# A change to a kernel

A Trainium2 kernel in raw Bass. Each change is traced through the code before it is run; then its result is given, and at the end why.

## The inputs

From the reference program:

~~~python
kernel_name = 'mk_macaron_d2_jaxref_r8_506da8'
~~~

The reference program's inputs, by name, type and shape:

~~~text
L0_attn_x: float32 [8, 512, 128]
L0_attn_W_in: float32 [512, 128]
L0_attn_conv_w: float32 [256, 4]
L0_attn_conv_b: float32 [256]
L0_attn_W_xproj: float32 [40, 256]
L0_attn_W_dt: float32 [256, 8]
L0_attn_b_dt: float32 [256]
L0_attn_A_log: float32 [256, 16]
L0_attn_D_skip: float32 [256]
L0_attn_W_out: float32 [128, 256]
L0_ffn_Wr: float32 [128, 8]
L0_ffn_W1: float32 [8, 128, 192]
L0_ffn_W2: float32 [8, 192, 128]
L0_ffn_W3: float32 [8, 128, 192]
L1_attn_Wq: float32 [128, 128]
L1_attn_bq: float32 [128]
L1_attn_Wk: float32 [128, 128]
L1_attn_bk: float32 [128]
L1_attn_Wv: float32 [128, 128]
L1_attn_bv: float32 [128]
L1_ffn_router_w: float32 [8, 128]
L1_ffn_experts_bias: float32 [8]
L1_ffn_w1: float32 [8, 128, 256]
L1_ffn_w3: float32 [8, 128, 256]
L1_ffn_w2: float32 [8, 256, 128]
L1_ffn_sw1: float32 [1, 128, 256]
L1_ffn_sw3: float32 [1, 128, 256]
L1_ffn_sw2: float32 [1, 256, 128]
~~~

## The kernel

This version passes the check below. Parts that the changes do not touch are left out, as marked.

~~~python
import concourse.bass as bass
from concourse import mybir
from contextlib import ExitStack
import numpy as np
BATCH, SEQ, DIM = 8, 512, 128
P = 128
TILES = SEQ // P
INNER, HALVES, STATES, TAPS, RANK = 256, 2, 16, 4, 8
EXPERTS = 8
HID0, HID1 = 192, 256
BLOCKS0 = EXPERTS * HID0 // P
BLOCKS1 = (EXPERTS + 1) * HID1 // P
GATES = EXPERTS + 1
PARTS = 3
REAL, IMAG = DIM // 2 + 1, DIM // 2 - 1
LN_EPS, MAG_EPS = 1e-5, 1e-8
COL, _at = {}, 0
for _name, _w in (("r0", EXPERTS), ("r1", EXPERTS), ("up0", BLOCKS0 * P), ("gate0", BLOCKS0 * P),
                  ("down0", BLOCKS0 * P), ("in", 2 * INNER), ("up1", BLOCKS1 * P),
                  ("gate1", BLOCKS1 * P), ("down1", BLOCKS1 * P)):
    COL[_name], _at = _at, _at + _w
SPLIT_COLS = _at
CHUNKS = 8
CHUNK = SPLIT_COLS // CHUNKS
CALLS = {0: dict(layer=0, xin="xb", xout="xc", set=0), 1: dict(layer=1, xin="xe", xout="xe", set=1),
         2: dict(layer=1, xin="xc", xout="xc", set=0), 3: dict(layer=0, xin="xl", xout="xa", set=1)}
MIXER_SET = 2
BLOCKS = (BLOCKS0, BLOCKS1)
HG, RING, LAG = 2, 3, 2
UNITS = HALVES * STATES
DECAY_RING, SCAN_RING = 8, 5
def selector_at(layer, k):
    if layer == 1:
        return k // 2 * P
    pair, r = divmod(k, 3)
    return (2 * pair * P, 2 * pair * P + P // 2, (2 * pair + 1) * P)[r]
class Step:
    def __init__(self, kind, c=None, k=None, n=None, t=None, src=None, set=None, layer=None):
        self.kind, self.c, self.k, self.n, self.t = kind, c, k, n, t
        self.src, self.set, self.layer = src, set, layer
        self.x_misc = self.x_mb = 0
def prep_steps(c):
    about = dict(src=CALLS[c]["xin"], set=CALLS[c]["set"], layer=CALLS[c]["layer"])
    return [Step(k, **about) for k in ("ln_a", "ln_b", "ln_c", "rt_a", "rt_b", "rt_c")]
def mamba_steps():
    about = dict(src="xa", set=MIXER_SET)
    m = [Step(k, **about) for k in ("ln_a", "ln_b", "ln_c")]
    m += [Step(k) for k in ("m_in", "m_conv", "m_xp", "m_bc", "m_dt", "m_sp")]
    for n in range(STATES + 2):
        if n % 2 == 0 and n < STATES:
            m.append(Step("m_exp", n=n))
        m += [Step("m_even", n=n), Step("m_odd", n=n)]
    return m + [Step(k) for k in ("m_z", "m_gate", "m_out")]
def attn_steps():
    about = dict(src="xc", set=MIXER_SET)
    return [Step(k, **about) for k in ("ln_a", "ln_b", "ln_c")] + \
        [Step("a_f", t=t) for t in range(TILES)] + \
        [Step(k) for k in ("a_mag", "a_kv", "a_cum", "a_o", "a_t", "a_i")]
def segment_steps(calls, mamba, attn, prep_next):
    steps = []
    mixer = mamba_steps() if mamba else []
    late = (attn_steps() if attn else []) + (prep_steps(0) if prep_next else [])
    before_3 = sum(BLOCKS[CALLS[c]["layer"]] for c in calls if c != 3)
    mixer_slots = before_3 + 1 if before_3 else BLOCKS0
    slot, pending = 0, None
    if calls and calls[0] != 0:
        steps += prep_steps(calls[0])
    for j, c in enumerate(calls):
        layer = CALLS[c]["layer"]
        blocks = BLOCKS[layer]
        follow = calls[j + 1] if j + 1 < len(calls) else None
        waits = follow is not None and CALLS[follow]["xin"] == CALLS[c]["xout"]
        chain = prep_steps(follow) if follow is not None and not waits else []
        for k in range(blocks):
            steps.append(Step("up", c=c, k=k))
            steps.append(Step("cb", c=c, k=k))
            if k >= 1:
                steps.append(Step("ac", c=c, k=k - 1))
            if k >= LAG:
                steps.append(Step("down", c=c, k=k - LAG))
            if k == 1 and pending is not None:
                steps.append(Step("yt", c=pending))
                pending = None
            if chain and k >= 3:
                steps.append(chain.pop(0))
            if mixer:
                for _ in range(-(-len(mixer) // max(1, mixer_slots - slot))):
                    steps.append(mixer.pop(0))
            elif c == 3 and late and k >= 2:
                for _ in range(-(-len(late) // max(1, blocks - k))):
                    steps.append(late.pop(0))
            slot += 1
        steps.append(Step("ac", c=c, k=blocks - 1))
        steps += [Step("down", c=c, k=k) for k in range(blocks - LAG, blocks)]
        steps += chain
        steps.append(Step("ye", c=c))
        pending = c
        if waits:
            steps.append(Step("yt", c=c))
            pending = None
            steps += prep_steps(follow)
    if pending is not None:
        steps.append(Step("yt", c=pending))
    return number(steps + mixer + late, calls)
def number(steps, calls):
    misc = mb = mc = blocks = 0
    has_out = 1 in calls
    first, scaled, x_at, c_at, x_by = {}, {}, {}, {}, {}
    nos = {}
    for s in steps:
        s.misc, s.mb, s.mc, s.has_out = misc, mb, mc, has_out
        kind = s.kind
        s.no = nos.get(kind, 0)
        nos[kind] = s.no + 1
        if s.c is not None:
            s.layer, s.set = CALLS[s.c]["layer"], CALLS[s.c]["set"]
            s.nth = calls.index(s.c)
            if kind == "up" and s.k == 0:
                first[s.c] = blocks
            s.b = first[s.c] + (s.k if s.k is not None else BLOCKS[s.layer])
            blocks += kind == "up"
        if kind == "cb":
            scaled[s.b] = misc + 1
        if kind == "ac":
            s.scaled = scaled[s.b]
        if kind == "ln_a":
            assert nos["ln_a"] - nos.get("ln_c", 0) <= 2
            s.x_misc, s.x_mb = x_by.get(s.src, (0, 0))
        if kind in ("ln_b", "ln_c"):
            assert [t.src for t in steps if t.kind == kind][s.no] == \
                [t.src for t in steps if t.kind == "ln_a"][s.no]
        if kind == "ln_c":
            x_at[s.set] = misc + 1
        if kind == "rt_c":
            c_at[s.set] = misc + 1
        if kind in ("up", "rt_a"):
            s.x_at = x_at.get(s.set, 0)
        if kind in ("m_in", "m_z", "a_f"):
            s.x_at = x_at[MIXER_SET]
        if kind == "cb":
            s.c_at = c_at.get(s.set, 0)
        if kind == "yt":
            s.xin, s.xout = CALLS[s.c]["xin"], CALLS[s.c]["xout"]
            s.x_misc, s.x_mb = x_by.get(s.xin, (0, 0))
            x_by[s.xout] = (misc + 1, 0)
        if kind in ("m_out", "a_i"):
            s.xin, s.xout = ("xa", "xb") if kind == "m_out" else ("xc", "xe")
            s.x_misc, s.x_mb = x_by.get(s.xin, (0, 0))
            x_by[s.xout] = (0, mb + 1)
        misc += kind in ("ln_c", "rt_a", "rt_c", "cb", "yt")
        mb += kind in ("m_in", "m_z", "m_dt", "m_xp", "m_out", "a_cum", "a_i") or \
            (kind == "m_even" and s.n < STATES) or (kind == "a_f" and s.t % 2 == 0)
        mc += kind in ("m_in", "m_z", "m_dt", "a_t") or \
            (kind == "m_odd" and 1 <= s.n <= STATES) or (kind == "a_f" and s.t % 2 == 1)
    return steps
def macaron_kernel(nc, x_dram, split_dram, proj_dram, xproj_dram, wdt_dram, wout_dram, vec_dram,
                   bias_dram, const_dram, identb_dram, sel_dram, selbc_dram, out_dram):
    f32, r32, bf16, u32 = mybir.dt.float32, mybir.dt.float32r, mybir.dt.bfloat16, mybir.dt.uint32
    ALU, ACT = mybir.AluOpType, mybir.ActivationFunctionType
    ctx = ExitStack()
    with ctx:
        def sb(name, shape, dt=f32):
            return ctx.enter_context(nc.sbuf_tensor(name, shape, dt))
        def bank(name):
            return ctx.enter_context(nc.psum_tensor(name, [P, SEQ], f32))
# ... lines 166 to 172 left out
        conv_w, a_log = vec[:, :, 0:TAPS], vec[:, :, TAPS:TAPS + STATES]
# ... lines 174 to 183 left out
        X = {n: sb(n, [P, TILES, DIM]) for n in ("xl", "xa", "xb", "xc", "xe")}
# ... lines 185 to 189 left out
        xt_hi, xt_lo = sb("xt_hi", [P, 3, SEQ], r32), sb("xt_lo", [P, 3, SEQ], r32)
# ... lines 191 to 201 left out
        val = sb("val", [P, RING, SEQ])
        act_hi, act_lo = sb("act_hi", [P, RING, SEQ], r32), sb("act_lo", [P, RING, SEQ], r32)
# ... lines 204 to 218 left out
        x_in = decay_flat[:, 0:HALVES * (TAPS - 1 + SEQ)].rearrange("p (h t) -> p h t", h=HALVES)
        conv = [decay_flat[:, j * wide:(j + 1) * wide].rearrange("p (h t) -> p h t", h=HALVES)
                for j in (2, 3)]
# ... lines 222 to 227 left out
        def piece(flat, at, *dims):
            n = int(np.prod(dims))
            ap = flat[:, at:at + n]
            if len(dims) == 2:
                return ap.rearrange("p (a b) -> p a b", a=dims[0])
            return ap.rearrange("p (a b c) -> p a b c", a=dims[0], b=dims[1])
# ... lines 234 to 242 left out
        h_ps = [bank(f"h_ps{j}") for j in range(HG)]
        g_ps = [bank(f"g_ps{j}") for j in range(HG)]
        y_ps, misc, m_b, m_c = bank("y_ps"), bank("misc"), bank("m_b"), bank("m_c")
        misc_bf = misc[:, :].bitcast(bf16)
        (h_full, g_full, silu_done, act_done, hi_done, lo_done, down_done, y_copied,
         misc_full, misc_free, mb_full, mb_free, mc_full, mc_free, ln_stats, ln_rstd, ln_xn,
         ln_hi, gap_ready, th_ready, comb_ready, xl_loaded, xe_final, out_stored,
         pad_zeroed, conv_done, u_ready, dtlo_ready, bc_copied, bc_hi, bc_rest_ready, bc_mid_ready,
# ... lines 251 to 253 left out
         pool_chain, arrived) = of_segment = [ctx.enter_context(nc.semaphore(name)) for name in (
            "h_full", "g_full", "silu_done", "act_done", "hi_done", "lo_done", "down_done",
            "y_copied", "misc_full", "misc_free", "mb_full", "mb_free", "mc_full",
            "mc_free", "ln_stats", "ln_rstd", "ln_xn", "ln_hi", "gap_ready", "th_ready",
            "comb_ready", "xl_loaded", "xe_final", "out_stored", "pad_zeroed", "conv_done",
# ... lines 259 to 263 left out
        go_sync, go_act, go_dve, go_pe = go = [ctx.enter_context(nc.semaphore(f"go_{e}"))
                                               for e in ("sync", "act", "dve", "pe")]
        w_loaded = [ctx.enter_context(nc.semaphore(f"w_loaded{j}")) for j in range(2)]
        small_loaded = ctx.enter_context(nc.semaphore("small_loaded"))
        block = ctx.enter_context(nc.Block())
        class Count:
            def __init__(self):
                self.n = 0
            def up(self):
                self.n += 1
                return self.n
        def preloaded(i):
            return isinstance(i, int) and i == -1
        def steps_of(i):
            calls = [c for c, on in ((0, 1 <= i <= BATCH), (1, 2 <= i <= BATCH + 1),
                                     (2, 1 <= i <= BATCH), (3, -1 <= i <= BATCH - 2)) if on]
            mamba = 0 <= i < BATCH
            return segment_steps(calls, mamba, 1 <= i <= BATCH, mamba)
        LOOP_FROM, LOOP_TO = 2, BATCH - 1
        def run(e, segment):
            for i in (-1, 0, 1):
                segment(i, steps_of(i))
            full = steps_of(LOOP_FROM)
            with e.Fori(LOOP_FROM, LOOP_TO) as i:
                segment(i, full)
            for i in range(LOOP_TO, BATCH + 2):
                segment(i, steps_of(i))
# ... lines 291 to 296 left out
        def _(sp):
# ... lines 298 to 309 left out
            def segment(i, steps):
                kinds = {(s.kind, s.c) for s in steps}
                if ("up", 3) in kinds and not preloaded(i):
                    sp.dma_start(X["xl"][:, :, :],
                                 x_dram[i + 1].rearrange("(t p) d -> p t d", p=P)) \
                        .then_inc(xl_loaded, 16)
                    sp.wait_ge(xl_loaded, 16)
                if ("yt", 1) in kinds:
                    sp.wait_ge(xe_final, 1)
                    sp.dma_start(out_dram[i - 2].rearrange("(t p) d -> p t d", p=P),
                                 X["xe"][:, :, :]).then_inc(out_stored, 16)
                    sp.wait_ge(out_stored, 16)
                sp.drain()
                sp.sem_inc(arrived, 1)
                sp.wait_ge(go_sync, 1)
                sp.sem_clear(go_sync)
            run(sp, segment)
        @block.tensor
        def _(pe):
            def mm3(out, w, x, first, last):
                nc.tensor.matmul(out, w[0], x[0], start=first, stop=False)
                nc.tensor.matmul(out, w[0], x[1], start=False, stop=False)
                return nc.tensor.matmul(out, w[1], x[0], start=False, stop=last)
            def weights(name, k, width=P):
                c = COL[name] + k * width
                return w_hi[:, c:c + width], w_lo[:, c:c + width]
# ... lines 336 to 348 left out
            def segment(i, steps):
                for s in steps:
# ... lines 351 to 389 left out
                    elif k == "up":
                        xs = xt_hi[:, s.set, :], xt_lo[:, s.set, :]
                        if s.k == 0:
                            if s.x_at > 0:
                                pe.wait_ge(misc_free, s.x_at)
                        if s.b - HG + 1 > 0:
                            pe.wait_ge(silu_done, s.b - HG + 1)
                        mm3(h_ps[s.b % HG][:, :], weights(f"up{s.layer}", s.k), xs, True, True) \
                            .then_inc(h_full, 1)
                        if s.b - HG + 1 > 0:
                            pe.wait_ge(act_done, s.b - HG + 1)
                        mm3(g_ps[s.b % HG][:, :], weights(f"gate{s.layer}", s.k), xs, True, True) \
                            .then_inc(g_full, 1)
                    elif k == "down":
                        if s.k == 0:
                            if s.nth > 0:
                                pe.wait_ge(y_copied, s.nth)
                        pe.wait_ge(lo_done, s.b + 1)
# ... lines 408 to 503 left out
        def _(act):
# ... lines 505 to 518 left out
            def segment(i, steps):
                for s in steps:
# ... lines 521 to 529 left out
                    elif k == "rt_c":
                        act.wait_ge(misc_full, s.misc + 1)
                        nc.scalar.activation(comb_t[:, s.set, :], misc_bf[0:PARTS * GATES, 0:SEQ],
                                             ACT.Copy).then_inc(misc_free, 1)
                    elif k == "up":
                        act.wait_ge(h_full, s.b + 1)
                        if s.b - RING + 1 > 0:
                            act.wait_ge(lo_done, s.b - RING + 1)
# ... lines 538 to 561 left out
                    elif k == "m_conv":
                        for h in range(HALVES):
                            act.wait_ge(conv_done, h + 1)
# ... lines 565 to 574 left out
                    elif k == "m_bc":
                        act.wait_ge(bc_copied, 1)
                        if s.mb > 0:
                            act.wait_ge(mb_free, s.mb)
                        nc.scalar.activation(bc3[0:STATES, :, :], bc, ACT.Copy).then_inc(bc_hi, 1)
                        act.wait_ge(bc_rest_ready, 1)
                        nc.scalar.activation(bc_mid, bc_rest, ACT.Copy).then_inc(bc_mid_ready, 1)
                        act.wait_ge(bc_mid_ready, 1)
                        nc.scalar.activation(bc3[32:32 + STATES, :, :], bc_mid, ACT.Copy) \
                            .then_inc(bc_parts, 1)
                    elif k == "m_sp":
# ... lines 586 to 590 left out
                        act.wait_ge(dtu_ready, 1)
# ... lines 592 to 594 left out
                    elif k == "m_exp":
                        act.wait_ge(dt_ready, 1)
                        act.wait_ge(dtu_ready, 1)
                        for unit in range(2 * s.n, 2 * s.n + 2 * HALVES):
# ... lines 599 to 610 left out
                    elif k == "a_mag":
# ... lines 612 to 616 left out
                        act.wait_ge(power_ready, 1)
# ... lines 618 to 628 left out
        def _(dve):
# ... lines 630 to 653 left out
            def segment(i, steps):
                count = Count()
                for s in steps:
                    k = s.kind
                    if k == "ln_a":
# ... lines 659 to 662 left out
                        if s.src == "xl" and not preloaded(i):
                            dve.wait_ge(xl_loaded, 16)
                        if s.no - 1 > 0:
                            dve.wait_ge(ln_rstd, s.no - 1)
# ... lines 667 to 739 left out
                    elif k == "ac":
# ... lines 741 to 744 left out
                        tt(val[:, r, :], val[:, r, :], g_ps[s.b % HG][:, :], ALU.mult) \
                            .then_inc(act_done, 1)
                    elif k == "yt":
                        if s.x_misc:
# ... lines 749 to 753 left out
                        dve.wait_ge(misc_full, s.misc + 1)
# ... lines 755 to 757 left out
                        if s.c == 1:
                            dve.wait_ge(misc_free, s.misc + 1)
                            dve.sem_inc(xe_final, 1)
                    elif k == "m_conv":
                        dve.wait_ge(pad_zeroed, 1)
                        if s.mb > 0:
                            dve.wait_ge(mb_free, s.mb)
                        if s.mc > 0:
                            dve.wait_ge(mc_free, s.mc)
                        for j in range(TAPS):
                            for h in range(HALVES):
                                src, dst = conv[(j + 1) % 2][:, h, :], conv[j % 2][:, h, :]
                                if j == 0:
                                    ts(dst, x_in[:, h, j:j + SEQ], conv_w[:, h, j:j + 1], None,
                                       ALU.mult).then_inc(dve_chain, 1)
                                    count.up()
                                    continue
                                if count.n - (1 if j < TAPS - 1 or h == 0 else 0) > 0:
                                    dve.wait_ge(dve_chain, count.n - (1 if j < TAPS - 1 or h == 0 else 0))
                                ins = stt(dst, x_in[:, h, j:j + SEQ], conv_w[:, h, j:j + 1], src,
                                          ALU.mult, ALU.add)
                                if j < TAPS - 1:
                                    ins.then_inc(dve_chain, 1)
                                    count.up()
                                else:
                                    ins.then_inc(conv_done, 1)
                    elif k == "m_bc":
# ... lines 785 to 787 left out
                        dve.wait_ge(bc_mid_ready, 1)
# ... lines 789 to 791 left out
                    elif k == "m_sp":
# ... lines 793 to 798 left out
                        dve.wait_ge(log_ready, 1)
# ... lines 800 to 818 left out
                    elif k in ("m_out", "a_i"):
# ... lines 820 to 823 left out
                        if k == "a_i" and s.has_out:
                            dve.wait_ge(out_stored, 16)
# ... lines 826 to 835 left out
                    elif k == "a_mag":
# ... lines 837 to 878 left out
        def _(pool):
            tt = nc.gpsimd.tensor_tensor
            def meet_all():
                pool.drain()
                pool.wait_ge(arrived, len(go))
                for sem in of_segment:
                    pool.sem_clear(sem)
                for sem in go:
                    pool.sem_inc(sem, 1)
            meet_all()
            def segment(i, steps):
                count = Count()
                def drive(s, unit):
                    n, h = divmod(unit, HALVES)
                    if s.mb + (s.kind == "m_even") > 0:
                        pool.wait_ge(mb_free, s.mb + (s.kind == "m_even"))
                    if unit - SCAN_RING + 1 > 0:
                        pool.wait_ge(y_added, unit - SCAN_RING + 1)
                    tt(scan[:, unit % SCAN_RING, :], dtu[:, h, :], b_sb[:, n % 2, :], ALU.mult) \
                        .then_inc(drive_ready, 1)
                for s in steps:
# ... lines 900 to 907 left out
                    elif k == "ac":
                        pool.wait_ge(hi_done, s.b + 1)
                        r = s.b % RING
                        tt(act_lo[:, r, :], val[:, r, :], act_hi[:, r, :].bitcast(f32), ALU.subtract) \
                            .then_inc(lo_done, 1)
                    elif k == "m_in":
                        nc.gpsimd.memset(x_in[:, :, 0:TAPS - 1], 0.0).then_inc(pad_zeroed, 1)
                    elif k == "m_sp":
# ... lines 916 to 946 left out
                    elif k == "a_mag":
# ... lines 948 to 951 left out
                        pool.wait_ge(mag_ready, 1)
# ... lines 953 to 959 left out
def kernel(**inputs):
# ... lines 961 to 964 left out
    def rows(w):
        n = w.shape[0] // P
        return w.reshape(n, P, -1).transpose(1, 0, 2).reshape(P, -1)
    def halves(v):
        return v.reshape(HALVES, P, -1).transpose(1, 0, 2)
    def ups(w):
        return w.transpose(1, 0, 2).reshape(DIM, -1)
    def with_shared(w, sw):
        return _np.concatenate([a["L1_ffn_" + w], a["L1_ffn_" + sw]], axis=0)
# ... lines 974 to 992 left out
    const = _np.concatenate([_np.eye(P), _np.triu(_np.ones((P, P))), idft, _np.ones((P, P)),
                             _np.tile(_np.arange(EXPERTS), (P, 1))], axis=1).astype(_np.float32)
# ... lines 995 to 1010 left out
    args = [nc.dram_tensor(name, v.shape, mybir.dt.from_np(v.dtype), kind="ExternalInput").ap()
            for name, v in arrays.items()]
    out = nc.dram_tensor("out_dram", (BATCH, SEQ, DIM), mybir.dt.float32, kind="ExternalOutput").ap()
# ... lines 1014 to 1017 left out
~~~

## The check

Each version is built for the chip and then run in the instruction-level simulator with its race detector on. The run must end, and the outputs must be finite and agree with the reference within bounds. A version can fail by a data race, a semaphore race, a deadlock, NaN or inf, wrong values, a read of memory that it has not written, or a refusal by the build. The simulator fills memory that was never written with NaN and refuses most reads of bytes that still belong to an earlier tile.

## Change 1, to the kernel above

~~~diff
--- before.py
+++ after.py
@@ -23,10 +23,12 @@
 CHUNKS = 8
 CHUNK = SPLIT_COLS // CHUNKS
 CALLS = {0: dict(layer=0, xin="xb", xout="xc", set=0), 1: dict(layer=1, xin="xe", xout="xe", set=1),
-         2: dict(layer=1, xin="xc", xout="xc", set=0), 3: dict(layer=0, xin="xl", xout="xa", set=1)}
+         2: dict(layer=1, xin="xc", xout="xc", set=0), 3: dict(layer=0, xin="xl", xout="xl", set=1)}
 MIXER_SET = 2
 BLOCKS = (BLOCKS0, BLOCKS1)
 HG, RING, LAG = 2, 3, 2
+EXP_STATES = 2
+MIXER_EXTRA = 2
 UNITS = HALVES * STATES
 DECAY_RING, SCAN_RING = 8, 5
 def selector_at(layer, k):
@@ -35,8 +37,9 @@
     pair, r = divmod(k, 3)
     return (2 * pair * P, 2 * pair * P + P // 2, (2 * pair + 1) * P)[r]
 class Step:
-    def __init__(self, kind, c=None, k=None, n=None, t=None, src=None, set=None, layer=None):
-        self.kind, self.c, self.k, self.n, self.t = kind, c, k, n, t
+    def __init__(self, kind, c=None, k=None, n=None, t=None, b=None, src=None,
+                 set=None, layer=None):
+        self.kind, self.c, self.k, self.n, self.t, self.b = kind, c, k, n, t, b
         self.src, self.set, self.layer = src, set, layer
         self.x_misc = self.x_mb = 0
 def prep_steps(c):
@@ -44,10 +47,11 @@
     return [Step(k, **about) for k in ("ln_a", "ln_b", "ln_c", "rt_a", "rt_b", "rt_c")]
 def mamba_steps():
     about = dict(src="xa", set=MIXER_SET)
-    m = [Step(k, **about) for k in ("ln_a", "ln_b", "ln_c")]
-    m += [Step(k) for k in ("m_in", "m_conv", "m_xp", "m_bc", "m_dt", "m_sp")]
+    m = [Step(k, **about) for k in ("ln_a", "ln_b", "ln_c")] + [Step("m_in")]
+    m += [Step("m_conv", t=t) for t in range(TAPS)]
+    m += [Step(k) for k in ("m_xp", "m_bc", "m_bc2", "m_dt", "m_sp", "m_sp2", "m_sp3")]
     for n in range(STATES + 2):
-        if n % 2 == 0 and n < STATES:
+        if n % EXP_STATES == 0 and n < STATES:
             m.append(Step("m_exp", n=n))
         m += [Step("m_even", n=n), Step("m_odd", n=n)]
     return m + [Step(k) for k in ("m_z", "m_gate", "m_out")]
@@ -55,70 +59,100 @@
     about = dict(src="xc", set=MIXER_SET)
     return [Step(k, **about) for k in ("ln_a", "ln_b", "ln_c")] + \
         [Step("a_f", t=t) for t in range(TILES)] + \
-        [Step(k) for k in ("a_mag", "a_kv", "a_cum", "a_o", "a_t", "a_i")]
-def segment_steps(calls, mamba, attn, prep_next):
-    steps = []
+        [Step(k) for k in ("a_pow", "a_mag", "a_rec", "a_kv", "a_cum", "a_o", "a_t", "a_i")]
+def segment_steps(calls, mamba, attn, next_xa):
+    blocks = [(c, k) for c in calls for k in range(BLOCKS[CALLS[c]["layer"]])]
+    steps, due = [], []
     mixer = mamba_steps() if mamba else []
-    late = (attn_steps() if attn else []) + (prep_steps(0) if prep_next else [])
-    before_3 = sum(BLOCKS[CALLS[c]["layer"]] for c in calls if c != 3)
-    mixer_slots = before_3 + 1 if before_3 else BLOCKS0
-    slot, pending = 0, None
-    if calls and calls[0] != 0:
-        steps += prep_steps(calls[0])
-    for j, c in enumerate(calls):
-        layer = CALLS[c]["layer"]
-        blocks = BLOCKS[layer]
-        follow = calls[j + 1] if j + 1 < len(calls) else None
-        waits = follow is not None and CALLS[follow]["xin"] == CALLS[c]["xout"]
-        chain = prep_steps(follow) if follow is not None and not waits else []
-        for k in range(blocks):
-            steps.append(Step("up", c=c, k=k))
-            steps.append(Step("cb", c=c, k=k))
-            if k >= 1:
-                steps.append(Step("ac", c=c, k=k - 1))
-            if k >= LAG:
-                steps.append(Step("down", c=c, k=k - LAG))
-            if k == 1 and pending is not None:
-                steps.append(Step("yt", c=pending))
-                pending = None
-            if chain and k >= 3:
-                steps.append(chain.pop(0))
-            if mixer:
-                for _ in range(-(-len(mixer) // max(1, mixer_slots - slot))):
-                    steps.append(mixer.pop(0))
-            elif c == 3 and late and k >= 2:
-                for _ in range(-(-len(late) // max(1, blocks - k))):
-                    steps.append(late.pop(0))
-            slot += 1
-        steps.append(Step("ac", c=c, k=blocks - 1))
-        steps += [Step("down", c=c, k=k) for k in range(blocks - LAG, blocks)]
-        steps += chain
-        steps.append(Step("ye", c=c))
-        pending = c
-        if waits:
-            steps.append(Step("yt", c=c))
-            pending = None
-            steps += prep_steps(follow)
-    if pending is not None:
-        steps.append(Step("yt", c=pending))
-    return number(steps + mixer + late, calls)
+    late = (prep_steps(0) if mamba else []) + (attn_steps() if attn else [])
+    last = 1 if len(calls) > 1 and 1 in calls else None
+    mixer_slots = sum(c != last for c, _ in blocks) + MIXER_EXTRA * (last == 1)
+    steps += [Step("x_e")] if calls[0] == 1 else []
+    steps += prep_steps(calls[0]) if calls[0] != 0 else []
+    chain, opened = [], set()
+    def follows(j):
+        at = calls.index(blocks[j][0]) + 1
+        if at == len(calls) or CALLS[calls[at]]["xin"] == CALLS[blocks[j][0]]["xout"]:
+            return None
+        return calls[at]
+    def step(kind, j):
+        c, k = blocks[j]
+        return Step(kind, c=c, k=k, b=j)
+    def tail(j):
+        if j - 2 >= done[0]:
+            done[0] = j - 1
+            steps.append(step("down", j - 2))
+            c, k = blocks[j - 2]
+            if k == BLOCKS[CALLS[c]["layer"]] - 1:
+                due.append(Step("ye", c=c, b=j - 1))
+                due.append(Step("yt", c=c, b=j - 1))
+    done = [0]
+    for j, (c, k) in enumerate(blocks):
+        if due:
+            steps.append(due.pop(0))
+        if j >= 1 and (j - 1) not in opened:
+            steps.append(step("ac", j - 1))
+        if ("uh", j) not in opened:
+            steps.append(step("uh", j))
+        ahead = j + 1 < len(blocks) and (blocks[j + 1][0] == c or follows(j) is not None)
+        if ahead:
+            if blocks[j + 1][0] != c:
+                steps += chain
+                chain = []
+            steps.append(step("uh", j + 1))
+            opened.add(("uh", j + 1))
+        steps.append(step("ug", j))
+        steps.append(step("cb", j))
+        if j >= 1 and (j - 1) not in opened:
+            steps.append(step("lo", j - 1))
+        tail(j)
+        if k == 0:
+            chain = prep_steps(follows(j)) if follows(j) is not None else []
+        if j == 4 and 1 in calls[1:]:
+            steps.append(Step("x_e"))
+        if chain and k >= 4:
+            steps.append(chain.pop(0))
+        if mixer:
+            for _ in range(-(-len(mixer) // max(1, mixer_slots - j))):
+                steps.append(mixer.pop(0))
+        elif c == last and late and k >= 4:
+            for _ in range(-(-len(late) // max(1, BLOCKS[CALLS[c]["layer"]] - k))):
+                steps.append(late.pop(0))
+        if not ahead:
+            opened.add(j)
+            steps += [step("ac", j), step("lo", j)]
+            tail(j + 1)
+            tail(j + 2)
+            steps += due
+            due = []
+            if j + 1 < len(blocks):
+                steps += prep_steps(blocks[j + 1][0])
+    steps += mixer + late
+    if next_xa:
+        steps.append(Step("x_a"))
+    return number(steps, calls)
+def lo_on_dve(b):
+    return b % 3 == 2
 def number(steps, calls):
-    misc = mb = mc = blocks = 0
-    has_out = 1 in calls
-    first, scaled, x_at, c_at, x_by = {}, {}, {}, {}, {}
+    misc = mb = mc = 0
+    los, lo_at, scaled, x_at, c_at, x_by = [0, 0], {}, {}, {}, {}, {}
     nos = {}
     for s in steps:
-        s.misc, s.mb, s.mc, s.has_out = misc, mb, mc, has_out
+        s.misc, s.mb, s.mc = misc, mb, mc
         kind = s.kind
         s.no = nos.get(kind, 0)
         nos[kind] = s.no + 1
         if s.c is not None:
             s.layer, s.set = CALLS[s.c]["layer"], CALLS[s.c]["set"]
             s.nth = calls.index(s.c)
-            if kind == "up" and s.k == 0:
-                first[s.c] = blocks
-            s.b = first[s.c] + (s.k if s.k is not None else BLOCKS[s.layer])
-            blocks += kind == "up"
+        if kind == "lo":
+            by_dve = lo_on_dve(s.b)
+            los[by_dve] += 1
+            lo_at[s.b] = by_dve, los[by_dve]
+        if kind == "down":
+            s.lo_dve, s.lo_at = lo_at[s.b]
+        if kind == "uh" and s.b >= RING:
+            s.lo_dve, s.lo_at = lo_at[s.b - RING]
         if kind == "cb":
             scaled[s.b] = misc + 1
         if kind == "ac":
@@ -133,18 +167,20 @@
             x_at[s.set] = misc + 1
         if kind == "rt_c":
             c_at[s.set] = misc + 1
-        if kind in ("up", "rt_a"):
+        if kind in ("uh", "ug", "rt_a"):
             s.x_at = x_at.get(s.set, 0)
         if kind in ("m_in", "m_z", "a_f"):
             s.x_at = x_at[MIXER_SET]
         if kind == "cb":
             s.c_at = c_at.get(s.set, 0)
+        if kind == "x_a":
+            s.x_misc, s.x_mb = x_by["xl"]
         if kind == "yt":
             s.xin, s.xout = CALLS[s.c]["xin"], CALLS[s.c]["xout"]
             s.x_misc, s.x_mb = x_by.get(s.xin, (0, 0))
             x_by[s.xout] = (misc + 1, 0)
         if kind in ("m_out", "a_i"):
-            s.xin, s.xout = ("xa", "xb") if kind == "m_out" else ("xc", "xe")
+            s.xin, s.xout = ("xa", "xb") if kind == "m_out" else ("xc", "xc")
             s.x_misc, s.x_mb = x_by.get(s.xin, (0, 0))
             x_by[s.xout] = (0, mb + 1)
         misc += kind in ("ln_c", "rt_a", "rt_c", "cb", "yt")
@@ -244,18 +280,18 @@
         g_ps = [bank(f"g_ps{j}") for j in range(HG)]
         y_ps, misc, m_b, m_c = bank("y_ps"), bank("misc"), bank("m_b"), bank("m_c")
         misc_bf = misc[:, :].bitcast(bf16)
-        (h_full, g_full, silu_done, act_done, hi_done, lo_done, down_done, y_copied,
+        (h_full, g_full, silu_done, act_done, hi_done, lo_done, lo_by_dve, lo_by_pool, down_done, y_copied,
          misc_full, misc_free, mb_full, mb_free, mc_full, mc_free, ln_stats, ln_rstd, ln_xn,
-         ln_hi, gap_ready, th_ready, comb_ready, xl_loaded, xe_final, out_stored,
-         pad_zeroed, conv_done, u_ready, dtlo_ready, bc_copied, bc_hi, bc_rest_ready, bc_mid_ready,
+         ln_hi, gap_ready, th_ready, comb_ready, xl_loaded, xe_final, xe_ready, out_stored,
+         pad_zeroed, tap_done, u_ready, dtlo_ready, bc_copied, bc_hi, bc_rest_ready, bc_mid_ready,
          bc_ready, bc_parts, negabs_ready, log_ready, dt_ready, dtu_ready, y_started,
          decay_ready, drive_ready, scan_done, hc_even, y_added, yz_ready, sq_ready,
          power_ready, mag_ready, mags_ready, kv_ready, out_spec_ready, dve_chain, act_chain,
          pool_chain, arrived) = of_segment = [ctx.enter_context(nc.semaphore(name)) for name in (
-            "h_full", "g_full", "silu_done", "act_done", "hi_done", "lo_done", "down_done",
+            "h_full", "g_full", "silu_done", "act_done", "hi_done", "lo_done", "lo_by_dve", "lo_by_pool", "down_done",
             "y_copied", "misc_full", "misc_free", "mb_full", "mb_free", "mc_full",
             "mc_free", "ln_stats", "ln_rstd", "ln_xn", "ln_hi", "gap_ready", "th_ready",
-            "comb_ready", "xl_loaded", "xe_final", "out_stored", "pad_zeroed", "conv_done",
+            "comb_ready", "xl_loaded", "xe_final", "xe_ready", "out_stored", "pad_zeroed", "tap_done",
             "u_ready", "dtlo_ready", "bc_copied", "bc_hi", "bc_rest_ready", "bc_mid_ready", "bc_ready",
             "bc_parts", "negabs_ready", "log_ready", "dt_ready", "dtu_ready", "y_started",
             "decay_ready", "drive_ready", "scan_done", "hc_even", "y_added", "yz_ready",
@@ -275,13 +311,12 @@
         def preloaded(i):
             return isinstance(i, int) and i == -1
         def steps_of(i):
-            calls = [c for c, on in ((0, 1 <= i <= BATCH), (1, 2 <= i <= BATCH + 1),
-                                     (2, 1 <= i <= BATCH), (3, -1 <= i <= BATCH - 2)) if on]
-            mamba = 0 <= i < BATCH
-            return segment_steps(calls, mamba, 1 <= i <= BATCH, mamba)
-        LOOP_FROM, LOOP_TO = 2, BATCH - 1
+            calls = [c for c, on in ((0, 1 <= i <= BATCH), (3, -1 <= i <= BATCH - 2),
+                                     (2, 1 <= i <= BATCH), (1, 2 <= i <= BATCH + 1)) if on]
+            return segment_steps(calls, 0 <= i < BATCH, 1 <= i <= BATCH, 3 in calls)
+        LOOP_FROM, LOOP_TO = 3, BATCH - 1
         def run(e, segment):
-            for i in (-1, 0, 1):
+            for i in range(-1, LOOP_FROM):
                 segment(i, steps_of(i))
             full = steps_of(LOOP_FROM)
             with e.Fori(LOOP_FROM, LOOP_TO) as i:
@@ -309,16 +344,21 @@
             sp.sem_clear(go_sync)
             def segment(i, steps):
                 kinds = {(s.kind, s.c) for s in steps}
-                if ("up", 3) in kinds and not preloaded(i):
+                if ("ug", 3) in kinds and not preloaded(i):
                     sp.dma_start(X["xl"][:, :, :],
                                  x_dram[i + 1].rearrange("(t p) d -> p t d", p=P)) \
                         .then_inc(xl_loaded, 16)
-                    sp.wait_ge(xl_loaded, 16)
-                if ("yt", 1) in kinds:
-                    sp.wait_ge(xe_final, 1)
-                    sp.dma_start(out_dram[i - 2].rearrange("(t p) d -> p t d", p=P),
+                if not isinstance(i, int) or i >= 3:
+                    sp.dma_start(out_dram[i - 3].rearrange("(t p) d -> p t d", p=P),
                                  X["xe"][:, :, :]).then_inc(out_stored, 16)
                     sp.wait_ge(out_stored, 16)
+                if ("ug", 3) in kinds and not preloaded(i):
+                    sp.wait_ge(xl_loaded, 16)
+                if isinstance(i, int) and i == BATCH + 1:
+                    sp.wait_ge(xe_final, 1)
+                    sp.dma_start(out_dram[BATCH - 1].rearrange("(t p) d -> p t d", p=P),
+                                 X["xe"][:, :, :]).then_inc(out_stored, 16)
+                    sp.wait_ge(out_stored, 32)
                 sp.drain()
                 sp.sem_inc(arrived, 1)
                 sp.wait_ge(go_sync, 1)
@@ -387,24 +427,25 @@
                             ins = nc.tensor.matmul(misc[:, :], sel[:, at:at + P], comb_t[:, s.set, :],
                                                    start=True, stop=True)
                         ins.then_inc(misc_full, 1)
-                    elif k == "up":
-                        xs = xt_hi[:, s.set, :], xt_lo[:, s.set, :]
-                        if s.k == 0:
-                            if s.x_at > 0:
-                                pe.wait_ge(misc_free, s.x_at)
-                        if s.b - HG + 1 > 0:
+                    elif k == "uh":
+                        if s.k == 0 and s.x_at > 0:
+                            pe.wait_ge(misc_free, s.x_at)
+                        if s.b >= HG:
                             pe.wait_ge(silu_done, s.b - HG + 1)
-                        mm3(h_ps[s.b % HG][:, :], weights(f"up{s.layer}", s.k), xs, True, True) \
-                            .then_inc(h_full, 1)
-                        if s.b - HG + 1 > 0:
+                        mm3(h_ps[s.b % HG][:, :], weights(f"up{s.layer}", s.k),
+                            (xt_hi[:, s.set, :], xt_lo[:, s.set, :]), True, True).then_inc(h_full, 1)
+                    elif k == "ug":
+                        if s.b >= HG:
                             pe.wait_ge(act_done, s.b - HG + 1)
-                        mm3(g_ps[s.b % HG][:, :], weights(f"gate{s.layer}", s.k), xs, True, True) \
-                            .then_inc(g_full, 1)
+                        mm3(g_ps[s.b % HG][:, :], weights(f"gate{s.layer}", s.k),
+                            (xt_hi[:, s.set, :], xt_lo[:, s.set, :]), True, True).then_inc(g_full, 1)
                     elif k == "down":
-                        if s.k == 0:
-                            if s.nth > 0:
-                                pe.wait_ge(y_copied, s.nth)
-                        pe.wait_ge(lo_done, s.b + 1)
+                        if s.k == 0 and s.nth > 0:
+                            pe.wait_ge(y_copied, s.nth)
+                        if s.lo_dve:
+                            pe.wait_ge(lo_by_dve, s.lo_at)
+                        else:
+                            pe.wait_ge(lo_by_pool, s.lo_at)
                         mm3(y_ps[:, :], weights(f"down{s.layer}", s.k),
                             (act_hi[:, s.b % RING, :], act_lo[:, s.b % RING, :]),
                             s.k == 0, s.k == BLOCKS[s.layer] - 1).then_inc(down_done, 1)
@@ -531,10 +572,13 @@
                         act.wait_ge(misc_full, s.misc + 1)
                         nc.scalar.activation(comb_t[:, s.set, :], misc_bf[0:PARTS * GATES, 0:SEQ],
                                              ACT.Copy).then_inc(misc_free, 1)
-                    elif k == "up":
+                    elif k == "uh":
                         act.wait_ge(h_full, s.b + 1)
-                        if s.b - RING + 1 > 0:
-                            act.wait_ge(lo_done, s.b - RING + 1)
+                        if s.b >= RING:
+                            if s.lo_dve:
+                                act.wait_ge(lo_by_dve, s.lo_at)
+                            else:
+                                act.wait_ge(lo_by_pool, s.lo_at)
                         nc.scalar.activation(val[:, s.b % RING, :], h_ps[s.b % HG][:, :], ACT.Silu) \
                             .then_inc(silu_done, 1)
                     elif k == "ac":
@@ -559,9 +603,9 @@
                                 ins = nc.scalar.activation(dt_pre[:, h, :], ps[:, :], ACT.Identity,
                                                            bias=b_dt[:, h, :])
                             ins.then_inc(free, 1)
-                    elif k == "m_conv":
+                    elif k == "m_conv" and s.t == TAPS - 1:
                         for h in range(HALVES):
-                            act.wait_ge(conv_done, h + 1)
+                            act.wait_ge(tap_done, HALVES * s.t + h + 1)
                             nc.scalar.activation(u[:, h, :], conv[1][:, h, :], ACT.Silu,
                                                  bias=conv_b[:, h, :]).then_inc(u_ready, 1)
                     elif k == "m_xp":
@@ -577,6 +621,7 @@
                         if s.mb > 0:
                             act.wait_ge(mb_free, s.mb)
                         nc.scalar.activation(bc3[0:STATES, :, :], bc, ACT.Copy).then_inc(bc_hi, 1)
+                    elif k == "m_bc2":
                         act.wait_ge(bc_rest_ready, 1)
                         nc.scalar.activation(bc_mid, bc_rest, ACT.Copy).then_inc(bc_mid_ready, 1)
                         act.wait_ge(bc_mid_ready, 1)
@@ -588,6 +633,7 @@
                         act.wait_ge(act_chain, 1)
                         nc.scalar.activation(neg_abs, dt_exp, ACT.Ln, bias=1.0) \
                             .then_inc(log_ready, 1)
+                    elif k == "m_sp3":
                         act.wait_ge(dtu_ready, 1)
                         for h in range(HALVES):
                             nc.scalar.activation(u[:, h, :], u[:, h, :], ACT.Copy,
@@ -595,7 +641,7 @@
                     elif k == "m_exp":
                         act.wait_ge(dt_ready, 1)
                         act.wait_ge(dtu_ready, 1)
-                        for unit in range(2 * s.n, 2 * s.n + 2 * HALVES):
+                        for unit in range(HALVES * s.n, HALVES * (s.n + EXP_STATES)):
                             n, h = divmod(unit, HALVES)
                             if unit - DECAY_RING + 1 > 0:
                                 act.wait_ge(scan_done, unit - DECAY_RING + 1)
@@ -608,12 +654,13 @@
                             act.wait_ge(drive_ready, 2 * s.n - 2)
                         nc.scalar.activation(b_sb[:, s.n % 2, :], m_b[:, :], ACT.Copy) \
                             .then_inc(mb_free, 1)
-                    elif k == "a_mag":
+                    elif k == "a_pow":
                         if s.mb > 0:
                             act.wait_ge(mb_free, s.mb)
                         if s.mc > 0:
                             act.wait_ge(mc_free, s.mc)
                         nc.scalar.activation(power, spec, ACT.Square).then_inc(sq_ready, 1)
+                    elif k == "a_mag":
                         act.wait_ge(power_ready, 1)
                         nc.scalar.activation(mag, power[:, :, :, 0:REAL], ACT.Sqrt) \
                             .then_inc(mag_ready, 1)
@@ -662,6 +709,8 @@
                             dve.wait_ge(mb_free, s.x_mb)
                         if s.src == "xl" and not preloaded(i):
                             dve.wait_ge(xl_loaded, 16)
+                        if s.src == "xe":
+                            dve.wait_ge(xe_ready, 1)
                         if s.no - 1 > 0:
                             dve.wait_ge(ln_rstd, s.no - 1)
                         for t in range(TILES):
@@ -744,6 +793,11 @@
                         r = s.b % RING
                         tt(val[:, r, :], val[:, r, :], g_ps[s.b % HG][:, :], ALU.mult) \
                             .then_inc(act_done, 1)
+                    elif k == "lo" and lo_on_dve(s.b):
+                        dve.wait_ge(hi_done, s.b + 1)
+                        r = s.b % RING
+                        tt(act_lo[:, r, :], val[:, r, :], act_hi[:, r, :].bitcast(f32), ALU.subtract) \
+                            .then_inc(lo_by_dve, 1)
                     elif k == "yt":
                         if s.x_misc:
                             dve.wait_ge(misc_free, s.x_misc)
@@ -751,40 +805,43 @@
                             dve.wait_ge(mb_free, s.x_mb)
                         if s.xin == "xl" and not preloaded(i):
                             dve.wait_ge(xl_loaded, 16)
+                        if s.xin == "xe":
+                            dve.wait_ge(xe_ready, 1)
                         dve.wait_ge(misc_full, s.misc + 1)
                         tt(X[s.xout][:, :, :], X[s.xin][:, :, :],
                            misc[:, :].rearrange("p (t d) -> p t d", t=TILES), ALU.add) \
                             .then_inc(misc_free, 1)
-                        if s.c == 1:
+                        if s.c == 1 and isinstance(i, int) and i == BATCH + 1:
                             dve.wait_ge(misc_free, s.misc + 1)
                             dve.sem_inc(xe_final, 1)
+                    elif k == "x_e":
+                        if not isinstance(i, int) or i >= 3:
+                            dve.wait_ge(out_stored, 16)
+                        nc.vector.tensor_copy(X["xe"][:, :, :], X["xc"][:, :, :]) \
+                            .then_inc(xe_ready, 1)
+                    elif k == "x_a":
+                        if s.x_misc:
+                            dve.wait_ge(misc_free, s.x_misc)
+                        nc.vector.tensor_copy(X["xa"][:, :, :], X["xl"][:, :, :])
                     elif k == "m_conv":
-                        dve.wait_ge(pad_zeroed, 1)
-                        if s.mb > 0:
+                        j = s.t
+                        if j == 0:
+                            dve.wait_ge(pad_zeroed, 1)
                             dve.wait_ge(mb_free, s.mb)
-                        if s.mc > 0:
                             dve.wait_ge(mc_free, s.mc)
-                        for j in range(TAPS):
-                            for h in range(HALVES):
-                                src, dst = conv[(j + 1) % 2][:, h, :], conv[j % 2][:, h, :]
-                                if j == 0:
-                                    ts(dst, x_in[:, h, j:j + SEQ], conv_w[:, h, j:j + 1], None,
-                                       ALU.mult).then_inc(dve_chain, 1)
-                                    count.up()
-                                    continue
-                                if count.n - (1 if j < TAPS - 1 or h == 0 else 0) > 0:
-                                    dve.wait_ge(dve_chain, count.n - (1 if j < TAPS - 1 or h == 0 else 0))
-                                ins = stt(dst, x_in[:, h, j:j + SEQ], conv_w[:, h, j:j + 1], src,
-                                          ALU.mult, ALU.add)
-                                if j < TAPS - 1:
-                                    ins.then_inc(dve_chain, 1)
-                                    count.up()
-                                else:
-                                    ins.then_inc(conv_done, 1)
+                        for h in range(HALVES):
+                            src, dst = conv[(j + 1) % 2][:, h, :], conv[j % 2][:, h, :]
+                            taken = x_in[:, h, j:j + SEQ], conv_w[:, h, j:j + 1]
+                            if j == 0:
+                                ts(dst, *taken, None, ALU.mult).then_inc(tap_done, 1)
+                            else:
+                                dve.wait_ge(tap_done, HALVES * (j - 1) + h + 1)
+                                stt(dst, *taken, src, ALU.mult, ALU.add).then_inc(tap_done, 1)
                     elif k == "m_bc":
                         dve.wait_ge(bc_hi, 1)
                         tt(bc_rest, bc, bc3[0:STATES, :, :], ALU.subtract) \
                             .then_inc(bc_rest_ready, 1)
+                    elif k == "m_bc2":
                         dve.wait_ge(bc_mid_ready, 1)
                         dve.wait_ge(bc_rest_ready, 1)
                         tt(bc3[64:64 + STATES, :, :], bc_rest, bc_mid, ALU.subtract) \
@@ -796,6 +853,7 @@
                             dve.wait_ge(mc_free, s.mc)
                         stt(neg_abs, dt_pre, -1.0, dt_pre, ALU.mult, ALU.min) \
                             .then_inc(negabs_ready, 1)
+                    elif k == "m_sp2":
                         dve.wait_ge(log_ready, 1)
                         stt(dt[:, :, :], dt_pre, 0.0, neg_abs, ALU.max, ALU.add) \
                             .then_inc(dt_ready, 1)
@@ -821,8 +879,6 @@
                             dve.wait_ge(misc_free, s.x_misc)
                         if s.x_mb:
                             dve.wait_ge(mb_free, s.x_mb)
-                        if k == "a_i" and s.has_out:
-                            dve.wait_ge(out_stored, 16)
                         dve.wait_ge(mb_full, s.mb + 1)
                         tt(X[s.xout][:, :, :], X[s.xin][:, :, :],
                            m_b[:, :].rearrange("p (t d) -> p t d", t=TILES), ALU.add) \
@@ -833,7 +889,7 @@
                         dve.wait_ge(full, uses + 1)
                         tt(spec[:, s.t].rearrange("p n d -> p (n d)"), ps[:, 0:3 * DIM], spec_bias[:, :],
                            ALU.add).then_inc(free, 1)
-                    elif k == "a_mag":
+                    elif k == "a_rec":
                         dve.wait_ge(mags_ready, 1)
                         nc.vector.reciprocal(rkv, rkv)
                         nc.vector.reciprocal(rq, mag[:, :, 0, :]).then_inc(dve_chain, 1)
@@ -881,8 +937,7 @@
             def meet_all():
                 pool.drain()
                 pool.wait_ge(arrived, len(go))
-                for sem in of_segment:
-                    pool.sem_clear(sem)
+                pool.sem_clear(range(of_segment[0].num, of_segment[-1].num + 1))
                 for sem in go:
                     pool.sem_inc(sem, 1)
             meet_all()
@@ -905,14 +960,14 @@
                         pool.wait_ge(pool_chain, count.up())
                         tt(rstd[:, s.no % 2, :], var_eps[:, :], minus_half[:, :], ALU.pow) \
                             .then_inc(ln_rstd, 1)
-                    elif k == "ac":
+                    elif k == "lo" and not lo_on_dve(s.b):
                         pool.wait_ge(hi_done, s.b + 1)
                         r = s.b % RING
                         tt(act_lo[:, r, :], val[:, r, :], act_hi[:, r, :].bitcast(f32), ALU.subtract) \
-                            .then_inc(lo_done, 1)
+                            .then_inc(lo_by_pool, 1)
                     elif k == "m_in":
                         nc.gpsimd.memset(x_in[:, :, 0:TAPS - 1], 0.0).then_inc(pad_zeroed, 1)
-                    elif k == "m_sp":
+                    elif k == "m_sp2":
                         pool.wait_ge(dt_ready, 1)
                         nc.gpsimd.memset(decay[:, :, 0:1], 0.0)
                         tt(dtu[:, :, :], dt[:, :, :], u[:, :, :], ALU.mult).then_inc(dtu_ready, 1)
@@ -944,11 +999,12 @@
                             pool.wait_ge(mc_free, s.mc)
                         pool.wait_ge(y_added, UNITS)
                         tt(u[:, :, :], u[:, :, :], dt[:, :, :], ALU.mult).then_inc(yz_ready, 1)
-                    elif k == "a_mag":
+                    elif k == "a_pow":
                         pool.wait_ge(sq_ready, 1)
                         pairs = power[:, :, :, 1:1 + IMAG]
                         tt(pairs, pairs, power[:, :, :, REAL:DIM], ALU.add) \
                             .then_inc(power_ready, 1)
+                    elif k == "a_mag":
                         pool.wait_ge(mag_ready, 1)
                         nc.gpsimd.tensor_scalar(mag, mag, MAG_EPS, None, ALU.add) \
                             .then_inc(pool_chain, 1)
~~~

### Trace

1. Hunks in order.
   - CALLS: call 3 now maps xl to xl. `EXP_STATES`, `MIXER_EXTRA` and a `b` field on Step are new.
   - `mamba_steps` and `attn_steps`: m_conv becomes four steps; m_bc, m_sp and a_mag are split.
   - `segment_steps` is rewritten: call order 0,3,2,1; `uh` runs one block ahead; `lo`, `x_e` and `x_a` are new.
   - `number`: `lo_at` per engine; attention writes xc in place.
   - Semaphores: `lo_by_dve`, `lo_by_pool`, `xe_ready`, `tap_done`.
   - `steps_of` and `run`: the loop starts at 3.
   - SP: stores `out_dram[i - 3]`; the last segment has a second store.
   - PE, ACT: up is split into uh and ug, with lo waits per engine.
   - DVE: lo for b%3==2, x_e, x_a, conv taps. Pool: range clear, the remaining lo.

2. Block schedule. Trip j=0: uh0, uh1, ug0, cb0. Trip j=1: ac0, uh2, ug1, cb1, lo0. Trip j=2: ac1, uh3, ug2, cb2, lo1, down0. Does `lo_at[s.b - RING]` exist for uh3? It needs lo0, which was numbered in trip 1. In general uh(j+1) needs lo(j-2), numbered in trip j-1. `scaled[s.b]` for ac(j-1) comes from cb(j-1), also earlier. No KeyError follows.

3. PSUM h banks. uh(j+1) writes h_ps[(j+1)%2], last used by block j-1. `pe.wait_ge(silu_done, s.b - HG + 1)` gives a threshold of j, which means silu 0..j-1 are done. ug(j) waits act_done >= j-1, so ac(j-2) has read g_ps[j%2]. Both banks are free before they are rewritten.

4. The val ring, three slots. ACT silu of b=j+1 overwrites the slot of j-2. The wait is on the engine that did lo(j-2). For b=5, lo_at[2]=(True,1): lo_by_dve>=1. For b=6, lo_at[3]: Pool did 0,1,3, so lo_by_pool>=3. For b=47 in segment 7 (48 blocks), b-3=44, and 44%3=2 is DVE's 15th. Each semaphore has one incrementing engine, so a count names one lo. That lo waited `hi_done`, hence the earlier readers of val are done as well.

5. act_lo slot 2 is now written by DVE and the other slots by Pool. Can DVE overwrite it before down(b-3) read it? DVE waits `hi_done, s.b + 1`. The ACT write of act_hi in the same ring must wait on down_done, but its lines are partly left out (538 to 561). The printed change keeps the same hi_done gate that Pool used, so nothing moves here.

6. Cycle across engines? ACT order in trip j is ac(j-1), uh(j+1). DVE order is ac(j-1), cb(j), lo(j-1). DVE lo(j-1) needs ACT ac(j-1), which needs DVE ac(j-1), already earlier. DVE cb(j) needs silu(j), from ACT in trip j-1. ACT uh(j+1) needs lo(j-2), from trip j-1. PE down(j-2) needs lo(j-2). Every wait points to an earlier step or forward within one step, so there is no cycle.

7. Flush when not ahead. Segment 7 has calls 0,2,1. At j=11, `follows` is None since xc feeds xc. `ac 11, lo 11`, then tail(12) gives down 10, tail(13) gives down 11 and adds ye and yt with b=12, the block count. Trip 12: 11 is in `opened`, so ac and lo are not repeated; done[0]=12, so tail(12) and tail(13) add nothing; tail(14) gives down 12. Nothing is duplicated or lost.

8. y_ps reuse in a loop segment. down 11 is in trip 13, ye at the start of trip 14, then down 12 in trip 14 with `y_copied >= nth`=1. The copy precedes the wait in step order, so the new group starts after it.

9. Sets. Calls 0 and 2 use set 0; 3 and 1 use set 1. prep(3) runs in call 0 and prep(2) in call 3 from k>=4: six steps in eight slots, then `steps += chain` before the first uh of the next call. Late prep(0) starts at k>=4 of call 1, after call 2's matmuls. The Trainium skill's TensorE page says matmuls complete in program order, so the transposes that precede the xt rewrite finish after the old readers. The sets hold.

10. Data through X. Call 0's yt is at trip 15 (k=3) and prep(2) ln_a at trip 16, waiting misc_free on x_by["xc"]. x_e at j==4 copies xc to xe before yt(0) overwrites xc. The ln_a of "xe" and the yt wait `xe_ready`. Segment 9 starts with x_e. Segment 2 copies the xc of segment 1's attention, which is written. No NaN read.

11. Output. Segment i runs call 1 on batch i-2; segment i+1 stores `out_dram[i+1-3]`, the same batch. Segment 3 stores 0 and segment 9 stores 6, then 7 after `xe_final` with a threshold of 32. Does x_e overwrite xe under the DMA? `dve.wait_ge(out_stored, 16)` comes first. The second store needs xe_final, which follows that wait, so it cannot satisfy it early.

12. xl and xa. yt(3) adds in place. x_a waits misc_free >= x_misc, then copies to xa as the last step, after m_out read xa. The next segment's DMA into xl starts after all engines arrive. The end of DVE's segment is left out; SP and Pool show drain before arrived. In segment -1, `x_by["xl"]` is set by yt(3).

13. The mixer. Its length is 3+1+4+7+44+3=62. With 44 slots, two steps a trip at first, it empties by j=43, k=1 of call 1; late starts at k=4, so prep(0) reads xb after m_out. The mixer's ln steps finish in trip 1, before any chain ln, so the asserts hold. Segment 1 has no call 1: slots 42, and late is appended at the end, after yt(2).

14. Conv taps. tap_done for (j,h) is 2j+h+1. Tap (1,0) waits 1, tap (3,1) waits 6, ACT waits 7 and 8. Taps write conv[j%2], whose earlier content was read by tap j-1 on the same engine; tap 3 writes conv[1], which ACT reads. The unconditional mb and mc waits are at least 1 after m_in. dve_chain loses six increments together with their `count.up()`, and segment 8 had no conv before either, so later users must already count.

15. Splits. m_bc2, m_sp2, m_sp3, a_pow and a_rec keep their waits and follow their producers: log_ready from m_sp to m_sp2, dtu_ready from m_sp2 to m_sp3, mags_ready from a_mag to a_rec. The tail of a_mag on Pool is left out.

16. Range clear. The names and the tuple match in place: lo_by_dve, lo_by_pool after lo_done; xe_ready after xe_final; tap_done for conv_done. The range runs from h_full to arrived and excludes go_*. It relies on consecutive, ascending numbers for one list; the printed code allocates them in one comprehension. The Trainium skill does not say. This stays the main residual doubt.

17. Nothing met so far breaks. The riskiest new access is the x_e write of xe against the output DMA, closed by `dve.wait_ge(out_stored, 16)`; next comes silu's overwrite of val, closed by the per-engine lo waits. The forecast is a pass, with doubt left on the range clear and the unseen lines.

Verdict before the run: it passes the check (chance of passing: 82 in 100).

### Result

The version passed the check.

## Why change 1 passed

A near version deadlocked:

~~~text
DeadlockException: Deadlock detected!
simulate(): machine quiescent with 45 timeline(s) still parked — deadlock:
  core 0 I-13411: parked on SemWait { wait: SyncWait { sync_type: semaphore, id: 125, ant_name: Some("xe_ready"), wait_mode: sem_ge_imm, wait_value: Some(1), wait_reg: None }, receive_overhead_ns: 7 }
  core 0 I-145: parked on SemWait { wait: SyncWait { sync_type: semaphore, id: 124, ant_name: Some("xe_final"), wait_mode: sem_ge_imm, wait_value: Some(1), wait_reg: None }, receive_overhead_ns: 0 }
[cut]
~~~

From that version to this one:

~~~diff
--- before.py
+++ after.py
@@ -66,6 +66,7 @@
     mixer = mamba_steps() if mamba else []
     late = (prep_steps(0) if mamba else []) + (attn_steps() if attn else [])
-    last = calls[-1] if len(calls) > 1 else None
+    last = 1 if len(calls) > 1 and 1 in calls else None
     mixer_slots = sum(c != last for c, _ in blocks) + MIXER_EXTRA * (last == 1)
+    steps += [Step("x_e")] if calls[0] == 1 else []
     steps += prep_steps(calls[0]) if calls[0] != 0 else []
     chain, opened = [], set()
@@ -108,5 +109,5 @@
         if k == 0:
             chain = prep_steps(follows(j)) if follows(j) is not None else []
-        if j == 4 and 1 in calls:
+        if j == 4 and 1 in calls[1:]:
             steps.append(Step("x_e"))
         if chain and k >= 4:
~~~

The easiest break is segment 9, where `steps_of` gives `calls = [1]`. `prep_steps(1)` then opens the segment, and its `ln_a` reads xe behind `dve.wait_ge(xe_ready, 1)`. The only increment of `xe_ready` is the copy in `x_e`, on the same engine, so `x_e` must come earlier in DVE's step order. The line `steps += [Step("x_e")] if calls[0] == 1 else []`, placed before the prep line, does that. `1 in calls[1:]` keeps the trip-4 copy for segments where call 1 comes later; there `ln_a` of xe belongs to call 2's chain, after the copy.

The near version had only the `j == 4 and 1 in calls` placement. In segment 9 DVE would reach the `ln_a` wait first and never issue the copy behind it. The message shows I-13411 parked on `xe_ready` >= 1, likely that `ln_a` wait. I-145 is parked on `xe_final` >= 1, the SP wait that only the last `yt` of call 1 releases. The rule is read from the code and confirmed by the message: an in-order engine cannot wait for an increment that it issues later. Reuse of xe after its store is held by `dve.wait_ge(out_stored, 16)`.

The trace in hindsight. The forecast was right. Step 10 decided it with "Segment 9 starts with x_e", but it did not say that a copy only at `j == 4` would stand behind its own waiter. Step 6 left `xe_ready` out of its cycle check, and step 17 ranked the output store first. Recounted and correct: 62 mixer steps over 44 slots, emptied at j=43; `lo_by_dve` 15 for block 44; tap waits 1, 6, 7 and 8; the second store's threshold 32. Steps 5, 12, 14 and 15 leaned on left-out lines, step 16 on unseen semaphore numbering. The pass settles these for the simulator, not for the chip.

To carry over. When a change adds a copy that signals a semaphore and places it by block number in a generated schedule, list every segment's call list, the one-call segments included, and check that the copy precedes each wait on that semaphore on the same engine.
